# A change to a kernel

A Trainium2 kernel in Tile for eight cores. Each change is traced through the code before it is run; then its result is given, and at the end why.

## The reference

~~~python
import numpy as np
import jax
import jax.numpy as jnp
def _softmax(x, axis=-1):
    return jax.nn.softmax(x, axis=axis)
def _gelu(x):
    return jax.nn.gelu(x, approximate=True)
def _silu(x):
    return jax.nn.silu(x)
def _sigmoid(x):
    return jax.nn.sigmoid(x)
def _layernorm(x, axis=-1, eps=1e-05):
    m = jnp.mean(x, axis=axis, keepdims=True)
    v = jnp.var(x, axis=axis, keepdims=True)
    return (x - m) / jnp.sqrt(v + eps)
def _scatter_add(tgt, idx, src, axis=0):
    return tgt.at[idx].add(src)
def _segment_sum(src, seg, n):
    return jax.ops.segment_sum(src, seg, n)
kernel_name = 'mk_adaln_d1_jaxref_r8_0d29f3'
def setup_float32(seed: int=0):
    np.random.seed(seed)
    _w = jnp.asarray
    def _L0_attn_setup():
        import jax, jax.numpy as jnp
        import numpy as np
        EPS = 1.1920929e-07
        def _rms(x):
            return x * jax.lax.rsqrt(jnp.mean(x * x, axis=-1, keepdims=True) + EPS)
        key = jax.random.key(0)
        k0, k1, k2, k3 = jax.random.split(key, 4)
        B, S, D, DFF = (4, 256, 256, 1024)
        x = jax.random.normal(k0, (B, S, D), dtype=jnp.float32)
        w_qkv = jax.random.normal(k1, (3 * D, D), dtype=jnp.float32) * 0.02
        w_swiglu = jax.random.normal(k2, (2 * DFF, D), dtype=jnp.float32) * 0.02
        w_out = jax.random.normal(k3, (D, DFF), dtype=jnp.float32) * 0.02
        return {'x': x, 'w_qkv': w_qkv, 'w_swiglu': w_swiglu, 'w_out': w_out}
    _L0_attn_in = _L0_attn_setup()
    def _L0_ffn_setup():
        import jax, jax.numpy as jnp
        import numpy as np
        DIM_IN = 256
        DIM_HIDDEN = 1024
        key = jax.random.key(0)
        k_x, k_g, k_u, k_d = jax.random.split(key, 4)
        s_in = 1.0 / np.sqrt(DIM_IN)
        s_hid = 1.0 / np.sqrt(DIM_HIDDEN)
        x = jax.random.normal(k_x, (4, 256, DIM_IN), dtype=jnp.float32)
        w_gate = jax.random.uniform(k_g, (DIM_HIDDEN, DIM_IN), jnp.float32, -s_in, s_in)
        w_up = jax.random.uniform(k_u, (DIM_HIDDEN, DIM_IN), jnp.float32, -s_in, s_in)
        w_down = jax.random.uniform(k_d, (DIM_IN, DIM_HIDDEN), jnp.float32, -s_hid, s_hid)
        return {'x': x, 'w_gate': w_gate, 'w_up': w_up, 'w_down': w_down}
    _L0_ffn_in = _L0_ffn_setup()
    _L0_c = _w((lambda *s: np.random.randn(*s).astype(np.float32) * 0.05)(1, 256))
    _L0_wmod = _w((lambda *s: np.random.randn(*s).astype(np.float32) * 0.05)(256, 6 * 256) * 256 ** (-0.5))
    _d = {'L0_attn_x': _L0_attn_in['x'], 'L0_attn_w_qkv': _L0_attn_in['w_qkv'], 'L0_attn_w_swiglu': _L0_attn_in['w_swiglu'], 'L0_attn_w_out': _L0_attn_in['w_out'], 'L0_ffn_w_gate': _L0_ffn_in['w_gate'], 'L0_ffn_w_up': _L0_ffn_in['w_up'], 'L0_ffn_w_down': _L0_ffn_in['w_down'], 'L0_c': _L0_c, 'L0_wmod': _L0_wmod}
    _x0 = _d['L0_attn_x']
    _d['L0_attn_x'] = jax.random.normal(jax.random.fold_in(jax.random.key(0), 1), (1, 2048, 256), dtype=_x0.dtype)
    del _x0
    return _d
def reference_float32(L0_attn_x, L0_attn_w_qkv, L0_attn_w_swiglu, L0_attn_w_out, L0_ffn_w_gate, L0_ffn_w_up, L0_ffn_w_down, L0_c, L0_wmod):
    def _L0_attn_ref(x, w_qkv, w_swiglu, w_out):
        import jax, jax.numpy as jnp
        import numpy as np
        EPS = 1.1920929e-07
        def _rms(x):
            return x * jax.lax.rsqrt(jnp.mean(x * x, axis=-1, keepdims=True) + EPS)
        qkv = _rms(x) @ w_qkv.T
        q, k, v = jnp.split(qkv, 3, axis=-1)
        q = _rms(q)
        k = _rms(k)
        w = jnp.exp(k)
        kv_cum = jnp.cumsum(w * v, axis=1)
        w_cum = jnp.cumsum(w, axis=1)
        y = jax.nn.sigmoid(q) * (kv_cum / (w_cum + 1e-06))
        uv = y @ w_swiglu.T
        u, g = jnp.split(uv, 2, axis=-1)
        return x + u * jax.nn.silu(g) @ w_out.T
    def _L0_ffn_ref(x, w_gate, w_up, w_down):
        import jax, jax.numpy as jnp
        import numpy as np
        DIM_IN = 256
        DIM_HIDDEN = 1024
        gate = jnp.einsum('bsd,hd->bsh', x, w_gate)
        up = jnp.einsum('bsd,hd->bsh', x, w_up)
        gated = jax.nn.silu(gate) * up
        return jnp.einsum('bsh,dh->bsd', gated, w_down)
    x = L0_attn_x
    mod = (_silu(L0_c) @ L0_wmod).reshape(L0_c.shape[0], 6, 1, -1)
    sa, ca, ga, sb, cb, gb = (mod[:, 0], mod[:, 1], mod[:, 2], mod[:, 3], mod[:, 4], mod[:, 5])
    ga = (2 * (ga >= 0) - 1) * jnp.maximum(jnp.abs(ga), 0.25)
    gb = (2 * (gb >= 0) - 1) * jnp.maximum(jnp.abs(gb), 0.25)
    h = _layernorm(x, axis=-1) * (1 + ca) + sa
    x = x + ga * _L0_attn_ref(h, L0_attn_w_qkv, L0_attn_w_swiglu, L0_attn_w_out)
    h = _layernorm(x, axis=-1) * (1 + cb) + sb
    x = x + gb * _L0_ffn_ref(h, L0_ffn_w_gate, L0_ffn_w_up, L0_ffn_w_down)
    return x
_drawn_inputs = setup_float32
def setup_float32(seed=0):
    import zlib
    import numpy as np
    out = dict(_drawn_inputs(seed))
    spreads = {}
    factors = {'L0_attn_w_qkv': 8.0,
     'L0_attn_w_swiglu': 8.0,
     'L0_attn_w_out': 8.0,
     'L0_ffn_w_gate': 8.0,
     'L0_ffn_w_up': 8.0,
     'L0_ffn_w_down': 8.0}
    for name, (base, spread) in spreads.items():
        noise = np.random.default_rng([zlib.crc32(name.encode()), seed]).standard_normal(out[name].shape)
        drawn = base * np.exp(spread * noise) if base else spread * noise
        out[name] = jnp.asarray(drawn.astype(out[name].dtype))
    for name, factor in factors.items():
        out[name] = (out[name] * factor).astype(out[name].dtype)
    return out
def setup_inputs():
    return {k: jnp.asarray(v).astype(jnp.bfloat16) for k, v in setup_float32(0).items()}
def reference(**inputs):
    out = reference_float32(**{k: v.astype(jnp.float32) for k, v in inputs.items()})
    return jax.tree.map(lambda v: v.astype(jnp.bfloat16), out)
~~~

## The kernel

This version passes the check below.

~~~python
import concourse.bass as bass
from concourse import mybir
from concourse.libnrt import PhysicalAddress, logical_to_physical_core_id
from concourse.kernels.custom_comms.operand import get_peer_info
F32 = mybir.dt.float32
BF = mybir.dt.bfloat16
ALU = mybir.AluOpType
AF = mybir.ActivationFunctionType
ET = mybir.EngineType
CORES = 8
P = 128
D = 256
H = 1024
RMS_EPS = 1.1920929e-07
QK_SCALE = 4096.0
EPS2 = QK_SCALE * QK_SCALE * RMS_EPS
LN_EPS = 1e-05
GROUP = [list(range(CORES))]
ALL = ("core_a", "core_b", "hbm")
PIECES = ((0, 1, 8), (1, 1, 4), (1, 4, 8))
def input_shard_spec():
    return {
        "L0_attn_x": (None, ALL, None),
        "L0_attn_w_swiglu": (ALL, None),
        "L0_attn_w_out": (None, ALL),
        "L0_ffn_w_gate": (ALL, None),
        "L0_ffn_w_up": (ALL, None),
        "L0_ffn_w_down": (None, ALL),
    }
def _to_rank0(arm):
    base = arm.logical - arm.logical % CORES
    at = lambda r: PhysicalAddress.from_phys(
        logical_to_physical_core_id(base + r, arm.node_id_4) % 128, node_id=arm.node_id_4
    )
    return arm.logical % CORES, at
def kernel(tc, ins, outs):
    nc = tc.nc
    pe, act, dve, pool, sp = nc.tensor, nc.scalar, nc.vector, nc.gpsimd, nc.sync
    x_d = ins["L0_attn_x"]
    out = outs[0]
    with (
        tc.sbuf_pool(name="sb", bufs=1) as sb,
        tc.psum_pool(name="ps", bufs=1) as ps,
        tc.manual_schedule(engines={ET.PE, ET.Activation, ET.DVE}),
    ):
        def S(name, shape, dt=F32):
            return sb.tile(shape, dt, name=name)
        def B(i, name, shape, dt=F32):
            return ps.tile(list(shape), dt, name=name, tag=f"b{i}", bufs=1)
        x = S("x", [P, 2, D], BF)
        c_sb = S("c_sb", [P, 2], BF)
        wqkv = S("wqkv", [P, 6, D], BF)
        wqkv_v = ins["L0_attn_w_qkv"].rearrange("(c p) d -> p c d", p=P)
        wmod_v = ins["L0_wmod"].rearrange("(p k) (s c) -> p k s c", k=2, s=6)
        wmod_a = S("wmod_a", [P, 2, 2, D], BF)
        wmod_g = S("wmod_g", [P, 2, 2, D], BF)
        wmod_b = S("wmod_b", [P, 2, 2, D], BF)
        wsw = S("wsw", [P, 2, D], BF)
        wsh = S("wsh", [P, 4, D], BF)
        sp.dma_start(out=x[:], in_=x_d[0].rearrange("(t p) d -> p t d", p=P))
        act.dma_start(out=c_sb[:], in_=ins["L0_c"][0].rearrange("(p k) -> p k", k=2))
        act.preload_act_table_set("natural_log_exp_and_others")
        sp.dma_start(out=wqkv[:, 2:4], in_=wqkv_v[:, 2:4])
        sp.dma_start(out=wmod_a[:], in_=wmod_v[:, :, 0:2])
        sp.dma_start(out=wqkv[:, 4:6], in_=wqkv_v[:, 4:6])
        sp.dma_start(out=wsw[:], in_=ins["L0_attn_w_swiglu"].rearrange("(i p) d -> p i d", p=P))
        sp.dma_start(out=wqkv[:, 0:2], in_=wqkv_v[:, 0:2])
        sp.dma_start(out=wmod_g[:], in_=wmod_v[:, :, 2:6:3])
        sp.dma_start(out=wsh[:, 1, :], in_=ins["L0_ffn_w_gate"][:, :])
        sp.dma_start(out=wsh[:, 2, :], in_=ins["L0_ffn_w_up"][:, :])
        for i, w in ((0, "attn_w_out"), (3, "ffn_w_down")):
            sp.dma_start(
                out=wsh[:, i, :].rearrange("p (k f) -> p k f", k=2),
                in_=ins[f"L0_{w}"].rearrange("(k p) f -> p k f", k=2),
            )
        sp.dma_start(out=wmod_b[:], in_=wmod_v[:, :, 3:5])
        ones = S("ones", [P, P], BF)
        dve.memset(ones[:], 1.0)
        inv128 = S("inv128", [P, 2, P], BF)
        pool.memset(inv128[:], 1.0 / P)
        warm_rhs = S("warm_rhs", [P, 512], BF)
        dve.memset(warm_rhs[:], 0.0)
        ident = S("ident", [P, P], BF)
        pool.affine_select(
            out=ident[:], in_=ones[:], pattern=[[-1, P]], compare_op=ALU.is_equal, fill=0.0, base=0, channel_multiplier=1
        )
        eps_ln = S("eps_ln", [P, 1])
        dve.memset(eps_ln[:], LN_EPS)
        neg_half = S("neg_half", [P, 2])
        pool.memset(neg_half[:], -0.5)
        st2 = [S(f"st2_{t}", [P, 9]) for t in range(2)]
        for t in range(2):
            pool.memset(st2[t][:, 6:8], 0.0)
            pool.memset(st2[t][:, 8:9], D * LN_EPS)
        tri = S("tri", [P, P], BF)
        pool.affine_select(
            out=tri[:], in_=ones[:], pattern=[[1, P]], compare_op=ALU.is_ge, fill=0.0, base=0, channel_multiplier=-1
        )
        plus_a = S("plus_a", [P, 4])
        pool.memset(plus_a[:, 0:2], 0.0)
        pool.memset(plus_a[:, 2:4], 1.0)
        allt = [S(f"allt{i}", [P, CORES, 2]) for i in range(2)]
        ones8 = S("ones8", [P, CORES, CORES])
        pool.memset(ones8[:], 1.0)
        below = S("below", [P, CORES, CORES])
        pool.affine_select(
            out=below[:],
            in_=ones8[:],
            pattern=[[1, CORES], [-1, CORES]],
            compare_op=ALU.is_gt,
            fill=0.0,
            base=0,
            channel_multiplier=0,
        )
        cc_ = S("cc_", [P, 2])
        th = S("th", [P, 2])
        sc1 = S("sc1", [P, 2])
        sc2 = S("sc2", [P, 2])
        sc = S("sc", [P, 2], BF)
        pool.tensor_scalar(cc_[:], c_sb[:], -80.0, None, ALU.max)
        act.activation(th[:], cc_[:], AF.Exp, scale=-1.0)
        pid = pool.partition_id()
        before = S("before", [P, 1, CORES])
        pool.tensor_copy(before[:], below[:, bass.ds(pid, 1), :])
        warm_ps = B(6, "warm_ps", [P, 512])
        def warm(n, cols=512, dst=None):
            for _ in range(n):
                pe.matmul(
                    (warm_ps if dst is None else dst)[:, 0:cols],
                    lhsT=ones[:],
                    rhs=warm_rhs[:, 0:cols],
                    start=True,
                    stop=True,
                )
        def copy(eng, o, i, scale=1.0):
            if eng is dve:
                dve.tensor_copy(o, i)
            else:
                act.activation(o, i, AF.Copy, scale=scale)
        def mod_cols(m, w, sc):
            for i in range(4):
                for k in range(2):
                    pe.matmul(
                        m[:, i : i + 1],
                        lhsT=w[:, k, i // 2, (i % 2) * P : (i % 2 + 1) * P],
                        rhs=sc[:, k : k + 1],
                        start=k == 0,
                        stop=k == 1,
                    )
        warm(6)
        warm(1, 256)
        st = [S(f"st{t}", [P, 6]) for t in range(2)]
        mv = [S(f"mv{t}", [P, 2]) for t in range(2)]
        lnv = [S(f"lnv{t}", [P, 1]) for t in range(2)]
        rstd = [S(f"rstd{t}", [P, 1]) for t in range(2)]
        xn = [S(f"xn{t}", [P, D], BF) for t in range(2)]
        def xnorm(t):
            dve.tensor_scalar(xn[t][:], x[:, t, :], mv[t][:, 0:1], rstd[t][:], ALU.subtract, ALU.mult)
        dve.bn_stats(st[0][:], x[:, 0, :])
        dve.bn_aggr(mv[0][:], st[0][:])
        dve.bn_stats(st[1][:], x[:, 1, :])
        dve.tensor_scalar(sc1[:], th[:], 1.0, None, ALU.add)
        dve.bn_aggr(mv[1][:], st[1][:])
        dve.reciprocal(sc2[:], sc1[:])
        for t in range(2):
            act.activation(lnv[t][:], mv[t][:, 1:2], AF.Ln, bias=eps_ln[:])
            act.activation(rstd[t][:], lnv[t][:], AF.Exp, scale=-0.5)
        xnorm(0)
        dve.tensor_tensor(sc[:], sc2[:], c_sb[:], ALU.mult)
        xnorm(1)
        wqkvT = S("wqkvT", [P, 2, 3 * D], BF)
        def w_T(bank, c0):
            w_ps = B(bank, f"w_ps{c0}", [P, 2, 2, P], BF)
            for k in range(2):
                for c in range(2):
                    pe.transpose(w_ps[:, k, c, :], wqkv[:, c0 + c, k * P : (k + 1) * P], ident[:])
            return w_ps
        def wT_copy(eng, w_ps, c0, scale=1.0):
            copy(
                eng,
                wqkvT[:, :, c0 * P : (c0 + 2) * P],
                w_ps[:].rearrange("p k c m -> p k (c m)"),
                scale,
            )
        wk_ps = w_T(0, 2)
        wT_copy(act, wk_ps, 2, QK_SCALE)
        xT_ps = {(t, j): B(((4, 3), (2, 6))[t][j], f"xT_ps{t}{j}", [P, P], BF) for t in range(2) for j in range(2)}
        m_ps = B(7, "m_ps", [P, 4])
        mod_cols(m_ps, wmod_a, sc)
        for t, j in ((0, 1), (0, 0), (1, 0), (1, 1)):
            pe.transpose(xT_ps[t, j][:], xn[t][:, j * P : (j + 1) * P], ident[:])
        wv_ps = w_T(1, 4)
        mod_a = S("mod_a", [P, 4])
        dve.tensor_tensor(mod_a[:], m_ps[:], plus_a[:], ALU.add)
        hTs = {(t, j): S(f"hT{t}{j}", [P, P], BF) for t in range(2) for j in range(2)}
        hT = lambda t, j: hTs[t, j][:]
        for t, j in ((0, 1), (0, 0), (1, 0), (1, 1)):
            if j:
                act.activation(hT(t, j), xT_ps[t, j][:], AF.Identity, scale=mod_a[:, 3:4], bias=mod_a[:, 1:2])
            else:
                dve.tensor_scalar(hT(t, j), xT_ps[t, j][:], mod_a[:, 2:3], mod_a[:, 0:1], ALU.mult, ALU.add)
        wT_copy(dve, wv_ps, 4)
        sw = [S(f"sw{i}", [P, 2, P], BF) for i in range(2)]
        swall = [S(f"swall{i}", [P, CORES, 2, P], BF) for i in range(2)]
        woall = [S(f"woall{k}", [P, CORES, P], BF) for k in range(2)]
        wall = [S(f"wall{i}", [P, CORES, 2, P], BF) for i in range(3)]
        recv = [S(f"recv{i}", [P, CORES, D], BF) for i in range(2)]
        cc_cm = tc.collective(
            replica_groups=GROUP,
            shared_outs=[allt[0][:], allt[1][:], swall[0][:], swall[1][:], *(w[:] for w in woall), *(w[:] for w in wall), recv[0][:], recv[1][:]],
            sems=9 + len(PIECES),
        )
        cc = cc_cm.__enter__()
        def sw_T(dst, i):
            for k in range(2):
                pe.transpose(dst[:, k, :], wsw[:, i, k * P : (k + 1) * P], ident[:])
        def sw_send(i, ps_):
            copy(dve, sw[i][:].rearrange("p c m -> p (c m)"), ps_.rearrange("p c m -> p (c m)"))
        def sw_broadcast(i):
            return cc.remote_dma_broadcast_einops(
                swall[i][:], sw[i][:], remote_sem=cc.sems[(2, 4)[i]], repeat="R p c f -> S p R c f"
            )
        kk = [B((4, 6)[t], f"kk{t}", [P, D]) for t in range(2)]
        vv = B(3, "vv", [P, 2, D])
        def proj(dst, t, lo):
            for j in range(2):
                pe.matmul(
                    dst,
                    lhsT=hT(t, j),
                    rhs=wqkvT[:, j, lo : lo + D],
                    start=j == 0,
                    stop=j == 1,
                )
        gram = [B((7, 5)[t], f"gram{t}", [P, P]) for t in range(2)]
        for t in range(2):
            proj(kk[t][:], t, D)
            for j in range(2):
                pe.matmul(gram[t][:], lhsT=hT(t, j), rhs=hT(t, j), start=j == 0, stop=j == 1)
        wq_ps = w_T(0, 0)
        sw_ps = B(2, "sw_ps", [P, 2, P], BF)
        sw_T(sw_ps, 0)
        proj(vv[:, 0, :], 0, 2 * D)
        mg_ps = B(5, "mg_ps", [P, 4])
        mod_cols(mg_ps, wmod_g, sc)
        gu_ps = B(7, "gu_ps", [P, 6, P], BF)
        for i in range(2):
            for k in range(2):
                pe.transpose(gu_ps[:, 2 * i + k, :], wsh[:, 1 + i, k * P : (k + 1) * P], ident[:])
        proj(vv[:, 1, :], 1, 2 * D)
        shf = [S(f"shf{i}", [P, 2, P], BF) for i in range(3)]
        inc_w = {}
        def w_broadcast(i):
            inc_w[i] = cc.remote_dma_broadcast_einops(
                wall[i][:], shf[i][:], remote_sem=cc.sems[(1, 6, 7)[i]], repeat="R p c f -> S p R c f"
            )
        msq2 = S("msq2", [P, 2])
        msq = [msq2[:, t : t + 1] for t in range(2)]
        r2 = S("r2", [P, 2])
        r = [r2[:, t : t + 1] for t in range(2)]
        lo_ = [S(f"lo{t}", [P, 1]) for t in range(2)]
        rk = [S(f"rk{t}", [P, 1]) for t in range(2)]
        scr = S("scr", [P, D], BF)
        scr2 = S("scr2", [P, P], BF)
        ss = [S(f"ss{t}", [P, 1]) for t in range(4)]
        for t in range(2):
            act.activation(scr[:], kk[t][:], AF.Square, accum_out=ss[t][:])
        for t in range(2):
            dve.tensor_tensor_reduce(
                out=scr2[:],
                in0=gram[t][:],
                in1=ident[:],
                scale=EPS2 / D,
                scalar=EPS2 * RMS_EPS,
                op0=ALU.mult,
                op1=ALU.add,
                accum_out=msq[t],
            )
            pool.tensor_tensor(r[t], msq[t], neg_half[:, 0:1], ALU.pow)
        def rms_scale(t, dst, ln, ssq):
            return (
                lambda: act.activation(ln[:], ssq[:], AF.Ln, scale=1.0 / D, bias=msq[t]),
                lambda: act.activation(dst[:], ln[:], AF.Exp, scale=-0.5),
            )
        def rms_scales(dst, ln, ssq):
            for step in range(2):
                for t in range(2):
                    rms_scale(t, dst[t], ln[t], ssq[t])[step]()
        rms_scales(rk, lo_, ss[0:2])
        tri_r = [S(f"tri_r{t}", [P, P], BF) for t in range(2)]
        def tri_r_(t):
            dve.tensor_scalar(tri_r[t][:], tri[:], r[t], EPS2**0.5, ALU.mult, ALU.mult)
        dve.tensor_scalar(
            wqkvT[:, :, 0:D].rearrange("p k (c m) -> p k c m", c=2), wq_ps[:], -QK_SCALE, None, ALU.mult
        )
        sw_send(0, sw_ps[:])
        inc_s = sw_broadcast(0)
        mg = S("mg", [P, 4])
        dve.tensor_copy(mg[:], mg_ps[:])
        tri_r_(0)
        def gu_copy(i):
            copy(
                dve,
                shf[i][:].rearrange("p c m -> p (c m)"),
                gu_ps[:, 2 * i : 2 * i + 2].rearrange("p c m -> p (c m)"),
            )
        gu_copy(0)
        tri_r_(1)
        sgn = S("sgn", [P, 4])
        gabs = S("gabs", [P, 4])
        gate = S("gate", [P, 4])
        pool.tensor_scalar(sgn[:], mg[:], 0.0, -0.5, ALU.is_ge, ALU.add)
        pool.tensor_tensor(gabs[:], sgn[:], mg[:], ALU.mult)
        pool.tensor_scalar(gabs[:], gabs[:], 0.125, 4.0, ALU.max, ALU.mult)
        pool.tensor_tensor(gate[:], gabs[:], sgn[:], ALU.mult)
        dg = {0: S("dga", [P, 2, P], BF), 3: S("dgb", [P, 2, P], BF)}
        def diag(i, k):
            pool.tensor_scalar(dg[i][:, k, :], ident[:], gate[:, i // 3 * 2 + k : i // 3 * 2 + k + 1], None, ALU.mult)
        q_ps = [B((1, 2)[t], f"q_ps{t}", [P, D]) for t in range(2)]
        for t in range(2):
            proj(q_ps[t][:], t, 0)
        sw_T(gu_ps[:, 4:6], 1)
        vw = [S(f"vw{t}", [P, 2 * D], BF) for t in range(2)]
        tot = [S(f"tot{i}", [P, 2]) for i in range(2)]
        for t in range(2):
            act.activation(vw[t][:, D : 2 * D], kk[t][:], AF.Exp, scale=rk[t][:])
            dve.tensor_tensor(vw[t][:, 0:D], vv[:, t, :], vw[t][:, D : 2 * D], ALU.mult)
        t_ps = [B((6, 0)[i], "t_ps", [P, 2]) for i in range(2)]
        r_col = lambda t: tri_r[t][:, P - 1 : P]
        cw = B(4, "cw", [P, 2, 2 * P])
        ckv = B(5, "ckv", [P, 2, 2 * P])
        def cumsum(dst, lo, tris, row):
            for j in range(2):
                f = slice(lo + j * P, lo + (j + 1) * P)
                pe.matmul(dst[:, j, 0:P], lhsT=vw[0][:, f], rhs=tris[0], start=True, stop=True)
                pe.matmul(dst[:, j, P : 2 * P], lhsT=vw[0][:, f], rhs=row, start=True, stop=False)
                pe.matmul(dst[:, j, P : 2 * P], lhsT=vw[1][:, f], rhs=tris[1], start=False, stop=True)
        def sums(dst, lo, one_of):
            for j in range(2):
                f = slice(lo + j * P, lo + (j + 1) * P)
                for t in range(2):
                    pe.matmul(t_ps[dst][:, j : j + 1], lhsT=vw[t][:, f], rhs=one_of(t), start=t == 0, stop=t == 1)
        def tot_send(i):
            dve.tensor_copy(tot[i][:], t_ps[i][:])
            return cc.remote_dma_broadcast_einops(
                allt[i][:], tot[i][:], remote_sem=cc.sems[(0, 5)[i]], repeat="R p f -> S p R f"
            )
        sums(1, D, lambda t: ones[:, 0:1])
        inc1 = tot_send(1)
        cumsum(cw, D, (tri[:], tri[:]), ones[:])
        sums(0, 0, r_col)
        cumsum(ckv, 0, (tri_r[0][:], tri_r[1][:]), r_col(0).to_broadcast([P, P]))
        diag(0, 0)
        gu_copy(1)
        sw_send(1, gu_ps[:, 4:6])
        inc = tot_send(0)
        inc_s1 = sw_broadcast(1)
        w_broadcast(0)
        diag(0, 1)
        diag(3, 0)
        diag(3, 1)
        cc.wait_inc(cc.sems[5], inc1, acquire=[allt[1][:]])
        cc.wait_inc(cc.sems[0], inc, acquire=[allt[0][:]])
        cc.wait_inc(cc.sems[2], inc_s, acquire=[swall[0][:]])
        cc.wait_inc(cc.sems[4], inc_s1, acquire=[swall[1][:]])
        e = S("e", [P, 2, D], BF)
        lq = [S(f"lq{t}", [P, 1]) for t in range(2)]
        rq = [S(f"rq{t}", [P, 1]) for t in range(2)]
        ope = {}
        def e_(t, lo, hi):
            act.activation(e[:, t, lo:hi], q_ps[t][:, lo:hi], AF.Exp, scale=rq[t][:])
        def sq(t):
            act.activation(scr[:], q_ps[t][:], AF.Square, accum_out=ss[2 + t][:])
        lr = [rms_scale(t, rq[t], lq[t], ss[2 + t]) for t in range(2)]
        sq(0)
        lr[0][0]()
        sq(1)
        lr[0][1]()
        lr[1][0]()
        e_(0, 0, P)
        lr[1][1]()
        e_(0, P, D)
        e_(1, 0, P)
        e_(1, P, D)
        mb = []
        def one_T(t, j):
            bank = B(((0, 6), (3, 1))[t][j], f"ope{t}{j}", [P, P + 4])
            ope[t, j] = bank[:, 0:P]
            if t == j == 0:
                mb.append(bank[:, P : P + 4])
            pe.matmul(ope[t, j], lhsT=ones[:], rhs=inv128[:, 0], start=True, stop=False, skip_group_check=True)
        def e_T(t, j):
            pe.matmul(ope[t, j], lhsT=e[:, t, j * P : (j + 1) * P], rhs=ident[:], start=False, stop=True, skip_group_check=True)
        cwc = S("cwc", [P, 2, 2 * P])
        sh_ps = None
        def sh_T(i):
            for k in range(2):
                pe.matmul(
                    sh_ps[:, i // 3, k, :],
                    lhsT=wsh[:, i, k * P : (k + 1) * P],
                    rhs=dg[i][:, k, :],
                    start=True,
                    stop=True,
                )
        def sh_copy(dst, i):
            copy(dve, dst[:].rearrange("p c m -> p (c m)"), sh_ps[:, i // 3].rearrange("p c m -> p (c m)"))
        sho = [S(f"sho{k}", [P, P], BF) for k in range(2)]
        one_T(0, 0)
        one_T(0, 1)
        one_T(1, 0)
        e_T(0, 0)
        e_T(0, 1)
        copy(dve, cwc[:].rearrange("p j t -> p (j t)"), cw[:].rearrange("p j t -> p (j t)"))
        mod_b = S("mod_b", [P, 4])
        den = S("den", [P, 2, 2 * P])
        lden = S("lden", [P, 2, 2 * P])
        rden = S("rden", [P, 2, 2 * P])
        yT = S("yT", [P, 2, 2 * P], BF)
        carry = [S(f"carry{i}", [P, 1]) for i in range(4)]
        parts = S("parts", [P, 4, CORES])
        def carries(i):
            dve.tensor_tensor_reduce(
                out=parts[:, i, :],
                in0=allt[i // 2][:, :, i % 2],
                in1=before[:, 0, :],
                scale=1.0,
                scalar=1e-06 if i >= 2 else 0.0,
                op0=ALU.mult,
                op1=ALU.add,
                accum_out=carry[i][:],
            )
        carries(2)
        carries(3)
        o = {}
        def attn_x(t):
            o[t] = B((6, 7)[t], f"o{t}", [P, D])
            pe.matmul(o[t][:], lhsT=ident[:], rhs=x[:, t, :], start=True, stop=False)
        def attn_h(t):
            for j in range(2):
                pe.matmul(
                    o[t][:, j * P : (j + 1) * P],
                    lhsT=hT(t, j),
                    rhs=dg[0][:, j, :],
                    start=False,
                    stop=False,
                )
        one_T(1, 1)
        e_T(1, 0)
        attn_x(1)
        e_T(1, 1)
        def den_(t):
            ts = slice(t * P, (t + 1) * P)
            for j in range(2):
                if t == j == 0:
                    carries(0)
                dve.scalar_tensor_tensor(
                    den[:, j, ts], cwc[:, j, ts], carry[2 + j][:], ope[t, j], ALU.add, ALU.mult
                )
        den_(0)
        den_(1)
        attn_h(1)
        mod_cols(mb[0], wmod_b, sc)
        sh_ps = B(3, "sh_ps", [P, 2, 2, P])
        sh_T(0)
        sh_T(3)
        attn_x(0)
        attn_h(0)
        def ln_(t, j):
            ts = slice(t * P, (t + 1) * P)
            act.activation(lden[:, j, ts], den[:, j, ts], AF.Ln)
        def rcp_(t, j):
            ts = slice(t * P, (t + 1) * P)
            act.activation(rden[:, j, ts], lden[:, j, ts], AF.Exp, scale=-1.0)
        ln_(0, 0)
        rcp_(0, 0)
        ln_(0, 1)
        ln_(1, 0)
        rcp_(0, 1)
        ln_(1, 1)
        rcp_(1, 0)
        rcp_(1, 1)
        def y_(t):
            ts = slice(t * P, (t + 1) * P)
            for j in range(2):
                if t == 0 and j:
                    carries(1)
                    sho_send(0)
                dve.scalar_tensor_tensor(
                    yT[:, j, ts], ckv[:, j, ts], carry[j][:], rden[:, j, ts], ALU.add, ALU.mult
                )
        inc_o = {}
        def sho_send(k):
            copy(dve, sho[k][:], sh_ps[:, 0, k])
            inc_o[k] = cc.remote_dma_broadcast_einops(
                woall[k][:], sho[k][:], remote_sem=cc.sems[(3, 8)[k]], repeat="R p f -> S p R f"
            )
        y_(0)
        sho_send(1)
        dve.tensor_tensor(mod_b[:], mb[0], plus_a[:], ALU.add)
        w_broadcast(1)
        y_(1)
        act.preload_act_table_set("silu_and_others")
        def mm_T(dst, wT, lo, n, inT, t):
            for c in range(n):
                for k in range(2):
                    pe.matmul(
                        dst[:, c, :], lhsT=wT(lo + c, k), rhs=inT[:, k, t * P : (t + 1) * P], start=k == 0, stop=k == 1
                    )
        def gate_half(bank, lo, hi, t, inT, gW, pieces=1):
            g_ps = B(bank, "g_ps", [P, hi - lo, P])
            mm_T(g_ps, gW, lo, hi - lo, inT, t)
            s = sb.tile([P, 4, P], BF, name="s", tag="s", bufs=4)
            n = (hi - lo) // pieces
            for i in range(0, hi - lo, n):
                act.activation(s[:, i : i + n, :], g_ps[:, i : i + n, :], AF.Silu)
            return s
        def up_half(a, bank, lo, hi, t, inT, uW, s):
            u_ps = B(bank, "u_ps", [P, hi - lo, P])
            mm_T(u_ps, uW, lo, hi - lo, inT, t)
            def mult(pieces=1, of=None):
                n = (hi - lo) // pieces
                for i in range(0, hi - lo, n) if of is None else (of,):
                    dve.tensor_tensor(a[:, lo + i : lo + i + n, :], u_ps[:, i : i + n, :], s[:, i : i + n, :], ALU.mult)
            return mult
        def up_gate(a, lo, hi, t, banks, inT, gW, uW, late=False, pieces=1):
            s = gate_half(banks[0], lo, hi, t, inT, gW, pieces)
            mult = up_half(a, banks[1], lo, hi, t, inT, uW, s)
            if late:
                return mult
            mult(pieces)
        def up_gate1(a, gu, lo, t, inT, gW, uW):
            mm_T(gu[:, 0, 1:2], gW, lo + 1, 1, inT, t)
            mm_T(gu[:, 1], uW, lo, 2, inT, t)
            s = sb.tile([P, 4, P], BF, name="s", tag="s", bufs=4)
            act.activation(s[:, 0:2, :], gu[:, 0], AF.Silu)
            dve.tensor_tensor(a[:, lo : lo + 2, :], gu[:, 1], s[:, 0:2, :], ALU.mult)
        sg_w = lambda ch, k: swall[ch // 4][:, 4 + ch % 4, k, :]
        su_w = lambda ch, k: swall[ch // 4][:, ch % 4, k, :]
        fg_w = lambda ch, k: wall[0][:, ch, k, :]
        fu_w = lambda ch, k: wall[1][:, ch, k, :]
        A, Z = (0, 1), (2, 3)
        h2T = S("h2T", [P, 2, 2 * P], BF)
        a = [S(f"a{t}", [P, 8, P], BF) for t in range(2)]
        b = [S(f"b{t}", [P, 8, P], BF) for t in range(2)]
        res = [recv[0][:, 0, :], S("res1", [P, D], BF)[:]]
        xc = [S(f"xc_{t}", [P, D], BF) for t in range(2)]
        dr = [S(f"dr_{t}", [P, P], BF) for t in range(2)]
        def attn_mm(t, lo, hi):
            for k in range(2):
                for ch in range(lo, hi):
                    pe.matmul(
                        o[t][:, k * P : (k + 1) * P],
                        lhsT=a[t][:, ch, :],
                        rhs=woall[k][:, ch % 4 * 2 + ch // 4, :],
                        start=False,
                        stop=k == 1 and ch == 7,
                    )
        def ln2_stats(t):
            mv2 = S(f"mv2_{t}", [P, 2])
            dve.bn_stats(st2[t][:, 0:6], o[t][:])
            dve.bn_aggr(mv2[:], st2[t][:])
            rs = S(f"rs_{t}", [P, 1])
            pool.tensor_tensor(rs[:], mv2[:, 1:2], neg_half[:, 0:1], ALU.pow)
            nm = S(f"nm_{t}", [P, 1])
            dve.tensor_scalar(nm[:], mv2[:, 0:1], -1.0, None, ALU.mult)
            return nm, rs
        def ln2_center(t, nm, rs):
            act.activation(xc[t][:], o[t][:], AF.Identity, bias=nm[:])
        def ln2_norm(t, nm, rs):
            dve.tensor_scalar(dr[t][:], ident[:], rs[:], None, ALU.mult)
        x2_ps = {}
        def ln2_T(t, step):
            for j in range(2):
                if step == 0:
                    x2_ps[j] = B((3, (1, 5)[t])[j], f"x2_ps{t}{j}", [P, P])
                    pe.matmul(
                        x2_ps[j][:], lhsT=xc[t][:, j * P : (j + 1) * P], rhs=dr[t][:], start=True, stop=True
                    )
                    continue
                dst = h2T[:, j, t * P : (t + 1) * P]
                if j:
                    dve.tensor_scalar(dst, x2_ps[j][:], mod_b[:, 3:4], mod_b[:, 1:2], ALU.mult, ALU.add)
                else:
                    act.activation(dst, x2_ps[j][:], AF.Identity, scale=mod_b[:, 2:3], bias=mod_b[:, 0:1])
        N1 = 176
        x2b = S("x2b", [P, D - N1])
        d1b = {}
        def ffn_mm(t, lo, hi):
            n = N1 if t else D
            if t and lo == 0:
                d1b[0] = B(0, "d1b", [P, D - N1])
            for c0, c1 in ((0, n), (n, D))[: t + 1]:
                for ch in range(lo, hi):
                    pe.matmul(
                        d1b[0][:] if c0 else o[t][:, 0:n],
                        lhsT=b[t][:, ch, :],
                        rhs=wall[2][:, ch].rearrange("p k f -> p (k f)")[:, c0:c1],
                        start=c0 > 0 and ch == 0,
                        stop=c0 == 0 or ch == 7,
                        skip_group_check=c0 == 0,
                    )
        def result(t):
            if t:
                act.activation(res[1][:, 0:N1], o[1][:, 0:N1], AF.Copy)
                dve.tensor_tensor(res[1][:, N1:D], d1b[0][:], x2b[:], ALU.add)
            else:
                dve.tensor_copy(res[0], o[0][:])
        ups = [B(i, "u_ps", [P, 4, P]) for i in (1, 2)]
        gates = [B(i, "g_ps", [P, 4, P]) for i in (0, 5)]
        for k in range(2):
            for ch in range(8):
                pe.matmul(
                    ups[ch // 4][:, ch % 4],
                    lhsT=su_w(ch, k),
                    rhs=yT[:, k, 0:P],
                    start=k == 0 and ch % 4 == 0,
                    stop=k == 1,
                    skip_group_check=True,
                )
        for i in range(2):
            mm_T(gates[i], sg_w, 4 * i, 4, yT, 0)
        s00 = S("s00", [P, 8, P], BF)
        u00 = S("u00", [P, 7, P], BF)
        def s00_mult(lo, hi, u):
            dve.tensor_tensor(a[0][:, lo:hi, :], u, s00[:, lo:hi, :], ALU.mult)
        copy(dve, u00[:, 0:4, :], ups[0][:])
        copy(dve, u00[:, 4:7, :], ups[1][:, 0:3, :])
        for lo in range(0, 8, 2):
            act.activation(s00[:, lo : lo + 2, :], gates[lo // 4][:, lo % 4 : lo % 4 + 2, :], AF.Silu)
            s00_mult(lo, min(lo + 2, 7), u00[:, lo : min(lo + 2, 7), :])
        s00_mult(7, 8, ups[1][:, 3:4, :])
        gu10 = B(4, "gu", [P, 2, 2, P])
        g10_ps, u10_ps = {0: gu10[:, 0]}, {0: gu10[:, 1]}
        s10 = sb.tile([P, 4, P], BF, name="s", tag="s", bufs=4)
        def s10_up(lo):
            if lo:
                u10_ps[lo] = B(1, "u_ps", [P, 2, P])[:]
            mm_T(u10_ps[lo], su_w, lo, 2, yT, 1)
        def s10_gate(lo):
            if lo:
                g10_ps[lo] = B(0, "g_ps", [P, 2, P])[:]
            mm_T(g10_ps[lo], sg_w, lo, 2, yT, 1)
        def s10_silu(lo):
            act.activation(s10[:, lo : lo + 2, :], g10_ps[lo], AF.Silu)
        def s10_mult(lo):
            c = slice(lo, lo + 2)
            dve.tensor_tensor(a[1][:, c, :], u10_ps[lo], s10[:, c, :], ALU.mult)
        s10_gate(0)
        s10_up(0)
        s10_silu(0)
        s10_mult(0)
        copy(act, shf[2][:].rearrange("p c m -> p (c m)"), sh_ps[:, 1].rearrange("p c m -> p (c m)"))
        w_broadcast(2)
        for k in range(2):
            cc.wait_inc(cc.sems[(3, 8)[k]], inc_o[k], acquire=[woall[k][:]])
        attn_mm(0, 0, 2)
        attn_mm(0, 2, 4)
        attn_mm(0, 4, 6)
        attn_mm(0, 6, 7)
        attn_mm(0, 7, 8)
        l0 = ln2_stats(0)
        s10_gate(2)
        s10_silu(2)
        s11 = gate_half(2, 4, 6, 1, yT, sg_w)
        s10_up(2)
        s10_mult(2)
        m11 = up_half(a[1], 5, 4, 6, 1, yT, su_w, s11)
        m11(2, of=0)
        ln2_center(0, *l0)
        ln2_norm(0, *l0)
        m11(2, of=1)
        up_gate(a[1], 6, 8, 1, (3, 4), yT, sg_w, su_w)
        attn_mm(1, 0, 3)
        ln2_T(0, 0)
        attn_mm(1, 3, 4)
        attn_mm(1, 4, 6)
        attn_mm(1, 6, 8)
        ln2_T(0, 1)
        l1 = ln2_stats(1)
        for i in range(3):
            cc.wait_inc(cc.sems[(1, 6, 7)[i]], inc_w[i], acquire=[wall[i][:]])
        f00 = up_gate(b[0], 0, 4, 0, Z, h2T, fg_w, fu_w, late=True)
        ln2_center(1, *l1)
        f00()
        ln2_norm(1, *l1)
        up_gate(b[0], 4, 6, 0, A, h2T, fg_w, fu_w)
        up_gate(b[0], 6, 8, 0, (4, 2), h2T, fg_w, fu_w)
        copy(act, x2b[:], o[1][:, N1:D])
        ffn_mm(0, 0, 2)
        ln2_T(1, 0)
        ffn_mm(0, 2, 6)
        ffn_mm(0, 6, 8)
        ln2_T(1, 1)
        result(0)
        up_gate(b[1], 0, 4, 1, A, h2T, fg_w, fu_w)
        s = gate_half(2, 4, 6, 1, h2T, fg_w)
        m4 = up_half(b[1], 3, 4, 5, 1, h2T, fu_w, s)
        s1 = gate_half(4, 6, 8, 1, h2T, fg_w)
        m5 = up_half(b[1], 5, 5, 6, 1, h2T, fu_w, s[:, 1:2, :])
        m6 = up_half(b[1], 6, 6, 8, 1, h2T, fu_w, s1)
        m4()
        m5()
        m6()
        ffn_mm(1, 0, 4)
        ffn_mm(1, 4, 6)
        ffn_mm(1, 6, 8)
        result(1)
        out_v = out[0].rearrange("(r t p) d -> t p r d", t=2, p=P)
        act.dma_start(out=out_v[1, :, 0, :], in_=res[1])
        for arm in tc.SwitchCoreId([ET.Pool, ET.SP], n=128):
            rank, at = _to_rank0(arm)
            if rank:
                peer = get_peer_info(arm.pa, at(0))
                for i, (t, lo, hi) in enumerate(PIECES):
                    if lo <= rank < hi:
                        cc.remote_dma(
                            recv[t][:, rank, :],
                            res[t],
                            remote_sem=cc.sems[9 + i],
                            pid=peer.peer_pid,
                            routing_id=peer.peer_routing_id,
                            dma_engine_mask=peer.peer_dma_mask,
                        )
            else:
                for i, (t, lo, hi) in enumerate(PIECES):
                    n = sum(get_peer_info(at(q), arm.pa).peer_dma_mask.bit_count() for q in range(lo, hi))
                    cc.wait_inc(cc.sems[9 + i], n, acquire=[recv[t][:, lo:hi]])
                    first = t if lo == 1 else lo
                    sp.dma_start(out=out_v[t, :, first:hi, :], in_=recv[t][:, first:hi])
        sp.keepalive_nop([sp.lower_ap(ap) for ap in (allt[0][:], allt[1][:], swall[0][:], swall[1][:], *(w[:] for w in wall), *(w[:] for w in woall), recv[1][:, 1:CORES, :])])
        sp.clobber_nop([sp.lower_ap(ap) for ap in (tot[0][:], tot[1][:], sw[0][:], sw[1][:], *(w[:] for w in shf), *(w[:] for w in sho), *res)])
        cc_cm.__exit__(None, None, None)
~~~

## The check

Each version is built for the chip and then run in the instruction-level simulator with its race detector on. The run must end, and the outputs must be finite and agree with the reference within bounds. A version can fail by a data race, a semaphore race, a deadlock, NaN or inf, wrong values, a read of memory that it has not written, or a refusal by the build. The simulator fills memory that was never written with NaN and refuses most reads of bytes that still belong to an earlier tile. Tile gives a tile its slot at its first write; tiles of one tag take their slots in the order in which the code first writes them, while other ready work may be reordered; a deadlock over slots is found when the kernel is built.

## Change 1, to the kernel above

~~~diff
--- before.py
+++ after.py
@@ -385,7 +385,7 @@
         def one_T(t, j):
             bank = B(((0, 6), (3, 1))[t][j], f"ope{t}{j}", [P, P + 4])
             ope[t, j] = bank[:, 0:P]
-            if t == j == 0:
+            if (t, j) == (0, 1):
                 mb.append(bank[:, P : P + 4])
             pe.matmul(ope[t, j], lhsT=ones[:], rhs=inv128[:, 0], start=True, stop=False, skip_group_check=True)
         def e_T(t, j):
@@ -408,6 +408,7 @@
         one_T(0, 1)
         one_T(1, 0)
         e_T(0, 0)
+        mod_cols(mb[0], wmod_b, sc)
         e_T(0, 1)
         copy(dve, cwc[:].rearrange("p j t -> p (j t)"), cw[:].rearrange("p j t -> p (j t)"))
         mod_b = S("mod_b", [P, 4])
@@ -452,17 +453,18 @@
             for j in range(2):
                 if t == j == 0:
                     carries(0)
+                if t == 0 and j:
+                    dve.tensor_tensor(mod_b[:], mb[0], plus_a[:], ALU.add)
                 dve.scalar_tensor_tensor(
                     den[:, j, ts], cwc[:, j, ts], carry[2 + j][:], ope[t, j], ALU.add, ALU.mult
                 )
         den_(0)
         den_(1)
         attn_h(1)
-        mod_cols(mb[0], wmod_b, sc)
+        attn_x(0)
         sh_ps = B(3, "sh_ps", [P, 2, 2, P])
         sh_T(0)
         sh_T(3)
-        attn_x(0)
         attn_h(0)
         def ln_(t, j):
             ts = slice(t * P, (t + 1) * P)
@@ -495,7 +497,6 @@
             )
         y_(0)
         sho_send(1)
-        dve.tensor_tensor(mod_b[:], mb[0], plus_a[:], ALU.add)
         w_broadcast(1)
         y_(1)
         act.preload_act_table_set("silu_and_others")
~~~

### Trace

1. The diff, hunk by hunk.
 - In `one_T`, the four spare columns `bank[:, P : P + 4]` go into `mb` for `(t, j) == (0, 1)` instead of (0, 0). By `((0, 6), (3, 1))[t][j]`, that moves them from bank 0 to bank 6.
 - `mod_cols(mb[0], wmod_b, sc)` now also stands between `e_T(0, 0)` and `e_T(0, 1)`.
 - In `den_`, the DVE add into `mod_b` now runs at t=0, j=1.
 - The old `mod_cols` call goes, and `attn_x(0)` (tile `o0`, tag b6) moves ahead of `sh_ps` (tag b3) and `sh_T`.
 - The old `mod_b` add after `sho_send(1)` goes.

2. Names and first writes. `mb` is filled by `one_T(0, 1)`, which runs before the new `mod_cols`. `mod_b = S("mod_b", [P, 4])` is created before `den_` is defined and called. `wmod_b` is loaded by the last `sp.dma_start` of the opening block, and nothing there waits on PE. `sc` was written long before. `plus_a` was set by the pool at the start. No name is unbound, and every operand has a writer.

3. Is the moved add legal? It reads `mb[0]` in PSUM and `plus_a` in SBUF, and writes SBUF in fp32. That is one PSUM tensor input on VectorE, the same operand kinds as before. It closes.

4. Slots of tag b6 up to `o0`, in write order: `warm_ps`, `xT_ps11`, `kk1`, `t_ps` for index 0, `ope01`, `o0`. Can `attn_x(0)`, now earlier, hang PE? `o0` needs the readers of `ope01` finished: the `mod_b` add and the `den_(0)` step with j=1, both on DVE. They need `mod_cols`, `e_T(0, 1)`, `cwc` and `carry[3]`, all issued before. `carries(2)` and `carries(3)` depend on `allt[1]`, already waited for. None of these depends on `attn_x(0)` or anything after it on PE. No cycle appears.

5. Tag b3: `sh_ps` follows `ope10`, read by `den_(1)` at j=0, which precedes it. `attn_x(0)` then `attn_h(0)` still accumulate in bank 6 in that order, and the `sh_T` matmuls between them write bank 3 only. That hunk is harmless.

6. Now the bits of bank 6. The PE order is as follows.
 - `one_T(0, 1)`: `start=True, stop=False`, columns 0..127, all 128 partitions. It writes 128 × 1/128 = 1.0 and sets those columns' bits.
 - `one_T(1, 0)` goes to bank 3 and `e_T(0, 0)` to bank 0.
 - `mod_cols` writes columns 128..131 of bank 6, with `start=k == 0`.
 - `e_T(0, 1)`: `start=False, stop=True`, columns 0..127.

7. Does the `start=True` in `mod_cols` stay within its own column? The Trainium skill's PSUM page says a first matmul clears the written-bits over the entire 2 KiB bank in the quadrants it writes, leaving the data. The output has 128 partitions, so all four quadrants are covered.
 - i=0, k=0 clears all of bank 6, columns 0..127 included, then sets column 128. k=1 adds there.
 - i=1 clears again and writes column 129. The finished data of column 128 stays.
 - i=3 ends with only column 131's bit set. The four `m` values are right.

8. `e_T(0, 1)` therefore finds columns 0..127 with clear bits, and without a start flag it overwrites them. `ope[0, 1]` holds e alone, not 1 + e. Previously the same matmuls ran after `e_T(0, 0)` had closed bank 0's sum, where clearing costs nothing.

9. Could a group check object first? `one_T` and `e_T` pass `skip_group_check=True`, and each column in `mod_cols` opens and closes its own group. The printed lines show no check that this interleaving trips.

10. Effect. `den_(0)` at j=1 computes (cw + carry) · e. Here e = exp(−q), because wq was scaled by `-QK_SCALE`. `rden` then makes `yT[:, 1, 0:P]` carry exp(q) in place of sigmoid(q) = 1/(1 + exp(−q)). At q = 0 that is 1 against 0.5, and at q = 2 it is 7.39 against 0.88. Half the features of the first 128 tokens on each core are affected. e is positive and q is RMS-normalised, so `Ln` sees positive finite values and no NaN arises. The error passes through swiglu and gate magnitudes of at least 0.25.

11. Weighing: slots, names and ordering hold. The lost 1.0 in bank 6 is fixed by PE program order, so it occurs on every schedule. The forecast is a run that ends with finite but wrong outputs.

Verdict before the run: it gives wrong values (chance of passing: 3 in 100).

### Result

The version gave wrong values.

~~~text
AssertionError: relative error 6.164518e+00 > 2e-2
assert 6.164518212647328 < 0.02
~~~

## Trying a fix

Steps 7, 8 and 10 found this fault. The relative error 6.164518 against 2e-2 in the message fits their lost 1.0 in `ope[0, 1]`. The repair tried here closes bank 6's sum with `e_T(0, 1)` before `mod_cols` starts; swapping the two lines keeps the early placement.

~~~diff
--- before.py
+++ after.py
@@ -409,6 +409,6 @@
         one_T(1, 0)
         e_T(0, 0)
+        e_T(0, 1)
         mod_cols(mb[0], wmod_b, sc)
-        e_T(0, 1)
         copy(dve, cwc[:].rearrange("p j t -> p (j t)"), cw[:].rearrange("p j t -> p (j t)"))
         mod_b = S("mod_b", [P, 4])
~~~

`e_T(0, 1)` now adds onto the 1.0 while its bits are set. The later starts in `mod_cols` clear only bits, so the finished sum stays, as it did in bank 0 before the change. `attn_x(0)` starts `o0` only after the DVE readers of `ope01`. The swap adds no tile, transfer or count. The remaining risk is a second fault hidden in the moved `mod_b` add or `attn_x(0)`, and no cycle is visible there. Chance of passing: 94 in 100.

The patched version passed the check.

The run confirms that closing the sum with `e_T(0, 1)` before `mod_cols` restores right values and that the slots do not deadlock; the patched version was not run on a chip. The patch cures the fault. It gives up only the call's place ahead of `e_T(0, 1)`: bank 6, the early `mod_b` add and the moved `attn_x(0)` stay, though no run tested those hunks alone.

## Why change 1 failed

The deciding rule is from the Trainium skill's PSUM page: a first matmul clears the written-bits, not the data, of the whole 2 KiB bank in every quadrant it writes. The earlier kernel ran `mod_cols` on bank 0 after `e_T(0, 0)` had closed the sum there. A chip would give wrong numbers too, since the page reports this clearing as measured on trn2.

The trace in hindsight. Steps 6 to 8 decided it, and they hold. Step 4's "already waited for" is loose: `cc.wait_inc` only declares that the count will come, and it is the read of `allt[1]` in `carries` that waits for it; the step's conclusion stands. The result settles step 9's doubt, since the run reached the comparison with the reference, and it bears out step 10's view that no NaN arises, since the error is finite. That the slots of steps 4 and 5 do not deadlock is confirmed by the patched version, which keeps `attn_x(0)` in its moved place. Step 9 rested on the printed lines showing no check rather than on a known rule.

To carry over. When a matmul with a start flag is moved into a PSUM bank where another sum is open, check whether that sum has a later matmul without the flag in the same quadrants: disjoint columns do not protect it.
